# A change to a kernel

A Trainium2 kernel in raw Bass. Each change is traced through the code before it is run; then its result is given, and at the end why.

## The inputs

The reference program's inputs, by name, type and shape:

~~~text
L0_attn_x: float32 [4, 1024, 256]
L0_attn_W_xproj: float32 [130, 256]
L0_attn_dt_bias: float32 [2]
L0_attn_A_log: float32 [2]
L0_attn_D: float32 [2]
L0_ffn_w1: float32 [256, 1024]
L0_ffn_b1: float32 [1024]
L0_ffn_w2: float32 [1024, 256]
L0_ffn_b2: float32 [256]
L1_attn_Wqkv: float32 [256, 768]
L1_attn_bqkv: float32 [768]
L1_attn_Wout: float32 [256, 256]
L1_attn_bout: float32 [256]
L1_attn_omega: float32 [2, 16, 16, 32]
L1_attn_quad_nodes: float32 [2]
L1_attn_quad_weights: float32 [2]
L1_ffn_router_w: float32 [8, 256]
L1_ffn_expert_bias: float32 [8]
L1_ffn_w1: float32 [8, 512, 256]
L1_ffn_w3: float32 [8, 512, 256]
L1_ffn_w2: float32 [8, 256, 512]
L1_ffn_sw1: float32 [2, 512, 256]
L1_ffn_sw3: float32 [2, 512, 256]
L1_ffn_sw2: float32 [2, 256, 512]
~~~

## The kernel

This version passes the check below. Parts that the changes do not touch are left out, as marked.

~~~python
from contextlib import ExitStack
import numpy as np
import concourse.bass as bass
from concourse import mybir
F32 = mybir.dt.float32
I32 = mybir.dt.int32
ALU = mybir.AluOpType
ACT = mybir.ActivationFunctionType
AX = mybir.AxisListType
P = 128
BATCH, SEQ, D = 4, 1024, 256
KD = D // P
CHUNK = 128
STEPS = SEQ // CHUNK
# ... lines 15 to 21 left out
EXPERTS, SHARED, TOPK, HID = 8, 2, 2, 512
HM = HID // P
F32R = mybir.dt.float32r
WCOLS = 2 * KD * HID + HM * D
W1AT, W3AT, W2AT = 0, KD * HID, 2 * KD * HID
TILES = STEPS * BATCH
SLOT = 256
EC = 1024
GROUPS = (TILES * P * TOPK - EXPERTS) // SLOT + EXPERTS
SLOTS = GROUPS * SLOT
PARTS = ((0, 0), (0, 1), (1, 0))
ZERO_DMAS = 13
XW = D + 4
ZERO_ROWS = SLOTS // (ZERO_DMAS * P)
SPARE = SLOT
PRIMED = 1
def prime(eng, sems):
    for sem in sems:
        eng.sem_inc(sem, PRIMED)
class Chain:
    def __init__(self, eng, sem, per_turn):
        self.eng, self.sem, self.per_turn, self.base, self.n = eng, sem, per_turn, 0, 0
# ... lines 44 to 47 left out
    def mark(self, ins):
        ins.then_inc(self.sem, 1)
        self.n += 1
    def wait(self):
        self.eng.wait_ge(self.sem, self.base + self.n)
# ... lines 53 to 68 left out
def wait(eng, sem, value):
    if not isinstance(value, int) or value > 0:
        eng.wait_ge(sem, value)
# ... lines 72 to 97 left out
QKT_AT = XTS_AT + 2 * KD * TOK * 4
# ... lines 99 to 106 left out
    def at(name, shape, offset, dt=F32):
        return nc.alloc_sbuf_tensor_at(prefix + name, shape, dt, offset=base + offset)
    def sb(name, shape, dt=F32):
        size = -(-4 * int(np.prod(shape[1:])) // 32) * 32
        span = next(sp for sp in spans if sp[0] + size <= sp[1])
        span[0] += size
        return at(name, shape, span[0] - size, dt)
    return at, sb
class Ahead:
    def __init__(self, nc, ctx, base):
        def at(name, shape, offset, dt=F32):
            return nc.alloc_sbuf_tensor_at("s_" + name, shape, dt, offset=base + offset)
        def sem(name):
            return ctx.enter_context(nc.semaphore("s_" + name))
# ... lines 121 to 132 left out
        self.xr = at("xr", [P, 2, BATCH, XW], XR_AT)
        self.xhl = at("xhl", [P, 2, 2, KD, TOK], XHL_AT, F32R)
        self.raw_in = [sem(f"raw_in{n}") for n in range(NCH)]
        self.x_in = [sem(f"x_in{k}") for k in range(2)]
        self.raw_hi, self.raw_lo, self.turned, self.xhi_ready, self.xlo_ready = (
            sem(n) for n in ("raw_hi", "raw_lo", "turned", "xhi_ready", "xlo_ready"))
# ... lines 139 to 145 left out
def phase_mixer(nc, x, xt, w, per_head, masks, w1, b1, w2, b2, later, ident, x2, xg, zeros_done, arow, drow,
# ... lines 147 to 152 left out
    with ExitStack() as ctx:
        at, sb = placed(nc, ahead.base, "b_", [[AFTER_BQ, ZZ_AT], [RAW_AT, XHL_AT], [AFTER_XHL, nc.sbuf_usable_end - ahead.base]])
        held = []
        def sem(name):
            held.append(nc.alloc_semaphore(name="b_" + name))
            return held[-1]
# ... lines 159 to 190 left out
        xr = at("xr", [P, 2, BATCH, D], QKT_AT)
# ... lines 192 to 198 left out
        after = at("after", [P, NB * P], SQ_AT)
# ... lines 200 to 220 left out
        s = {n: sem(n) for n in names if n != "stored"}
        s["stored"] = x2_stored
        xt_in = [sem(f"xt_in{k}") for k in range(2)]
        first_in = [sem(f"first_in{n}") for n in range(STEPS)]
        xr_in = [sem(f"xr_in{k}") for k in range(2)]
        block = ctx.enter_context(nc.Block())
        MASKS = 16 * 4
        LAST = STEPS - 1
# ... lines 229 to 238 left out
        def flat(ap):
            return ap.rearrange("p k n -> p (k n)")
# ... lines 241 to 263 left out
        def _(sp):
# ... lines 265 to 273 left out
            def store_sums(part):
                lo, hi = NB * parts[part].start, NB * parts[part].stop
                sp.wait_ge(s["rows_out"], 2 * part + 1)
                sp.dma_start(arow.rearrange("c (n l) -> (c n) l", l=P)[lo:hi], turned_rows[0:hi - lo, part, 0]).then_inc(s["rows_stored"], 16)
                sp.wait_ge(s["rows_stored"], 32 * part + 16)
            def store_growth(part):
                lo, hi = NB * parts[part].start, NB * parts[part].stop
                sp.wait_ge(s["rows_out"], 2 * part + 2)
# ... lines 282 to 285 left out
            sp.dma_start(xr[:, 0], x[0]).then_inc(xr_in[0], 16)
            sp.dma_start(w1raw, flat(w1)).then_inc(s["raw_in0"], 16)
# ... lines 288 to 295 left out
            sp.dma_start(w2raw, flat(w2)).then_inc(s["raw_in1"], 16)
            sp.dma_start(xr[:, 1], x[1]).then_inc(xr_in[1], 16)
# ... lines 298 to 301 left out
            def body(i, k):
                more = has_ssd(i) and (not isinstance(i, int) or i + 2 < STEPS)
                if more:
# ... lines 305 to 310 left out
                    sp.dma_start(xr[:, k], x[i + 2]).then_inc(xr_in[k], 16)
# ... lines 312 to 319 left out
                if is_(i, NEXT - 1):
                    sp.wait_ge(s["w_lo"], 2)
                    sp.dma_start(w2raw[:, 0:WQ], flat(wqkv)).then_inc(s["next_in"], 16)
                    sp.dma_start(w2raw[:, WQ:WQ + WO], flat(wout)).then_inc(s["next_in"], 16)
# ... lines 324 to 327 left out
                    sp.wait_ge(s["stored"], PRIMED + 16)
                    sp.dma_start(x0[:], x2[0]).then_inc(x0_in, 16)
                if ends_ffn(i) and not is_(i, STEPS + 1):
                    sp.wait_ge(s["out_ready"], PRIMED + i - 1)
                    sp.dma_start(x2[i - 2], out[:]).then_inc(s["stored"], 16)
                if is_(i, NEXT):
                    sp.wait_ge(s["next_lo"], 1)
                    sp.dma_start(omr, flat(omega)).then_inc(s["omega_in"], 16)
            turns(sp, body)
        @block.gpsimd
        def _(gp):
# ... lines 339 to 342 left out
            def clear(n):
                gp.dma_start(cleared[n], zeros[:]).then_inc(zeros_done, 16)
# ... lines 345 to 377 left out
        def _(pe):
# ... lines 379 to 449 left out
            def body(i, k):
                more = has_ssd(i) and (not isinstance(i, int) or i + 1 < STEPS)
                for m in range(MT):
# ... lines 453 to 472 left out
                    if second(i) and m == 2:
                        decay_rows(1)
                        pe.wait_ge(s["dec_ready"], 4)
                        pe.wait_ge(s["rows_out"], 4)
# ... lines 477 to 525 left out
            def sums_of(part):
# ... lines 527 to 529 left out
                pe.transpose(ps[0:n_rows, O + 1, 0:P], af, ids[:]).then_inc(s["rows_turned"], 1)
# ... lines 531 to 533 left out
            def decay_rows(part):
                n_rows = NB * (parts[part].stop - parts[part].start)
                pe.wait_ge(s["dec_ready"], 2 * part + 1)
                pe.wait_ge(s["rows_out"], 2 * part + 1)
                pe.transpose(ps[0:n_rows, O + 1, P:2 * P], dec[:, 0, parts[part]].rearrange("p c n -> p (c n)"), ids[:]).then_inc(s["rows_turned"], 1)
# ... lines 539 to 550 left out
        def _(act):
# ... lines 552 to 575 left out
            def apply_fed(i):
                if ends_ffn(i) and not is_(i, STEPS + 1):
                    act.wait_ge(s["scales_ready"], i + 1)
                    act.wait_ge(s["stored"], PRIMED + 16 * (i - 2))
# ... lines 580 to 585 left out
            def body(i, k):
                more = has_ssd(i) and (not isinstance(i, int) or i + 1 < STEPS)
                for m in range(MT):
# ... lines 589 to 605 left out
                    if is_(i, NEXT) and m == 2:
                        act.wait_ge(s["next_in"], 32)
                        act.activation(flat(wq[:, 0]), w2raw[:, 0:WQ], ACT.Copy)
                        act.activation(flat(wo[:, 0]), w2raw[:, WQ:WQ + WO], ACT.Copy).then_inc(s["next_hi"], 1)
                    if is_(i, STEPS - 1) and m in (4, 5):
                        next_high(m - 4)
                    if is_(i, STEPS) and m == MT - 1:
                        act.wait_ge(s["omega_scaled"], 1)
                        act.activation(flat(om[:, 0]), omr, ACT.Copy).then_inc(s["omega_hi"], 1)
# ... lines 615 to 650 left out
            act.activation(flat(w1s[:, 0]), w1raw, ACT.Copy).then_inc(s["w1_hi"], 1)
# ... lines 652 to 655 left out
            act.activation(flat(w2s[:, 0]), w2raw, ACT.Copy).then_inc(s["w2_hi"], 1)
# ... lines 657 to 659 left out
        def _(ve):
# ... lines 661 to 664 left out
            ve.tensor_scalar(spare[:], spare[:], SPARE - 1, TILES * P, ALU.bitwise_and, ALU.bitwise_or).then_inc(s["zeros_set"], 1)
# ... lines 666 to 692 left out
            def rows_out(part, n):
                steps = parts[part].stop - parts[part].start
                ve.wait_ge(s["rows_turned"], 2 * part + n + 1)
                ve.tensor_copy(turned_rows[0:steps * NB, part, n], ps[0:steps * NB, O + 1, n * P:(n + 1) * P]).then_inc(s["rows_out"], 1)
# ... lines 697 to 789 left out
            def next_low():
                ve.wait_ge(s["next_hi"], 1)
                ve.tensor_tensor(flat(wq[:, 1]), w2raw[:, 0:WQ], flat(wq[:, 0]).bitcast(F32), ALU.subtract)
                ve.tensor_tensor(flat(wo[:, 1]), w2raw[:, WQ:WQ + WO], flat(wo[:, 0]).bitcast(F32), ALU.subtract).then_inc(s["next_lo"], 1)
# ... lines 794 to 833 left out
            def body(i, k):
# ... lines 835 to 852 left out
                if second(i):
                    rows_out(1, 0)
                    ve.wait_ge(s["w2_hi"], 1)
                    ve.tensor_tensor(flat(w2s[:, 1]), w2raw, flat(w2s[:, 0]).bitcast(F32), ALU.subtract).then_inc(s["w_lo"], 1)
# ... lines 857 to 897 left out
            ve.tensor_tensor(flat(w1s[:, 1]), w1raw, flat(w1s[:, 0]).bitcast(F32), ALU.subtract).then_inc(s["w_lo"], 1)
# ... lines 899 to 903 left out
def phase_attention(nc, x2, bout, masks, x3, routed_w, wlo, ps, ids, rows_out, x2_stored, x3_stored, early, x0, fc, ahead, shared_w):
    with ExitStack() as ctx:
        at, sb = placed(nc, ahead.base, "c_", [[WHL_AT + 8 * KB, WHL_AT + 24 * KB], [WHL_AT + 32 * KB, WHL_AT + 48 * KB],
                                               [AFTER_XHL, nc.sbuf_usable_end - ahead.base], [AFTER_BQ, ZZ_AT + BATCH * D * 4]])
        def sem(name):
            return ctx.enter_context(nc.semaphore("c_" + name))
        wq, wo, om = next_weights(early)
        tri = ahead.tri
        xr = x0
# ... lines 913 to 935 left out
        eraw_in = [sem(f"eraw_in{k}") for k in range(2)]
        elo_out = sem("elo_out")
        ehi_ready = sem("ehi_ready")
        elo_ready = sem("elo_ready")
# ... lines 940 to 944 left out
        s = {n: sem(n) for n in names if n != "stored"}
# ... lines 946 to 950 left out
        LAST = STEPS - 1
# ... lines 952 to 1010 left out
        def _(sp):
            prime(sp, [s[n] for n in ("out_ready", "stored")])
            sp.dma_start(tri[:], masks[0]).then_inc(s["weights_in"], 16)
            sp.dma_start(bo[:], bout.partition_broadcast(P)).then_inc(s["weights_in"], 16)
            sp.dma_start(xr[:], x2[1]).then_inc(s["x_in"], 16)
# ... lines 1016 to 1019 left out
            def body(i):
                if is_step(i + 2) and (not isinstance(i, int) or i + 2 < STEPS):
                    sp.wait_ge(s["x_done"], x_index(i, "FT", 1) + 1)
                    sp.dma_start(xr[:], x2[i + 2]).then_inc(s["x_in"], 16)
# ... lines 1024 to 1026 left out
                if is_step(i - 1) and not last_rows(i):
                    sp.wait_ge(s["out_ready"], PRIMED + i)
                    sp.dma_start(x3[i - 1], out[:]).then_inc(s["stored"], 16)
                if isinstance(i, int) and i == LAST - 1:
                    sp.wait_ge(s["stored"], PRIMED + 16 * 2)
                    for n in range(2):
                        sp.dma_start(ahead.xr[:, n, :, 0:D], x3[n]).then_inc(ahead.x_in[n], 16)
# ... lines 1034 to 1046 left out
        def _(gp):
            def split_expert_weights(i, chunks):
                for c in chunks:
# ... lines 1050 to 1056 left out
                    gp.dma_start(wlo[:, bass.ds(n * EC, EC)], elo[:].bitcast(F32)).then_inc(elo_out, 16)
# ... lines 1058 to 1115 left out
        def _(pe):
# ... lines 1117 to 1121 left out
            def x_step(i, name, a, n):
# ... lines 1123 to 1131 left out
                if name == "FT":
                    if a == 0:
                        pe.wait_ge(s["x_in"], 16 * step)
# ... lines 1135 to 1156 left out
                elif name == "BC":
                    for b in range(BATCH):
                        mm = pe.transpose(ps[:, xp, b * P:(b + 1) * P], cr[:, b, 8 * a:8 * (a + 1), :], ids[:])
# ... lines 1160 to 1189 left out
            def turn_keys(n, u):
                wait(pe, "kr_ready", n)
                for b in range(BATCH):
                    mm = pe.transpose(ps[:, KT, b * P:(b + 1) * P], kf[:, u % 4, b * P:(b + 1) * P], ids[:])
# ... lines 1194 to 1218 left out
            def turn_shared_rows():
                pe.wait_ge(ahead.x_in[0], 16)
                pe.wait_ge(s["clip_done"], PAIRS_ALL)
                for kd in range(KD):
                    for b in range(BATCH):
                        mm = pe.transpose(ps[:, FB + kd, b * P:(b + 1) * P], ahead.xr[:, 0, b, kd * P:(kd + 1) * P], ids[:])
# ... lines 1225 to 1241 left out
        def _(act):
# ... lines 1243 to 1277 left out
            def normalise(i):
                act.wait_ge(s["stats_ready"], i)
                act.wait_ge(x2_stored, PRIMED + 16 * STEPS)
                act.wait_ge(s["stored"], PRIMED + 16 * (i - 1))
# ... lines 1282 to 1284 left out
            def body(i):
                for t in range(PAIRS):
# ... lines 1287 to 1303 left out
                    if 1 <= t <= EPER and (not isinstance(i, int) or 1 <= i < LAST):
                        expert_high(i, t - 1)
                    if isinstance(i, int) and i == LAST and 2 <= t < 4:
# ... lines 1307 to 1309 left out
            with act.Fori(2, LAST) as i:
                body(i)
            body(LAST)
            body(STEPS)
        @block.vector
        def _(ve):
# ... lines 1316 to 1434 left out
            def body(i):
# ... lines 1436 to 1440 left out
                for t in range(PAIRS):
# ... lines 1442 to 1469 left out
                    if isinstance(i, int) and i == LAST and 4 <= t < 6:
                        shared_low(t - 4)
                    if last_rows(i) and t == 4:
                        split_shared_rows()
            body(0)
            body(1)
            with ve.Fori(2, LAST) as i:
# ... lines 1477 to 1483 stand in the diff
            return ctx.enter_context(nc.sbuf_tensor("d_" + name, shape, dt))
        def sem(name):
            return ctx.enter_context(nc.semaphore("d_" + name))
        whl, tri, xr, xhl = ahead.whl, ahead.tri, ahead.xr, ahead.xhl
        fence = sb("fence", [P, (AFTER_XHL - WHL_AT) // 4])
        ones = nc.alloc_sbuf_tensor_at("d_ones", [P, P], F32, offset=ahead.base + ONES_AT)
# ... lines 1490 to 1493 left out
        z = rows_out
        names = ("consts_in", "iota_set", "xt_ready", "logits_done", "lg_ready",
                 "h_done", "silu_done", "g_ready", "ghi_ready", "glo_ready", "g_used", "z_ready", "paid", "stage_in", "staged",
                 "last_ready", "last_out", "kept_out", "diff_ready", "ex_ready", "sel_ready", "sums_done", "sums_read", "routed", "own")
        s = {n: sem(n) for n in names}
        s["stored"] = xs_stored
        s["raw_hi"], s["raw_lo"], s["turned"], s["xhi_ready"], s["xlo_ready"] = (
            ahead.raw_hi, ahead.raw_lo, ahead.turned, ahead.xhi_ready, ahead.xlo_ready)
# ... lines 1502 to 1507 stand in the diff
        LAST = STEPS - 1
        ROWS = 16 * BATCH * TOPK
        T, H, O = 0, 2, 6
        BIG = 3.0e38
        assert W3AT == CC and W2AT == 2 * CC
        whlf = whl[:].rearrange("p t e n -> p t (e n)")
        spare = lambda e, lo, n: wall[:, e, lo:lo + n]
        both = wall[:].rearrange("p e n -> p (e n)")
# ... lines 1516 to 1518 left out
        stage = both[:, 6 * WCOLS:6 * WCOLS + 2 * BATCH * XW].rearrange("p (k b d) -> p k b d", k=2, b=BATCH)
        used = [0]
        def small(*shape):
# ... lines 1522 to 1526 left out
            assert used[0] <= WCOLS
            flat_ = wall[:, 3, lo:lo + n]
# ... lines 1529 to 1533 left out
        lg, cand, oh0, oh1, incl, tmp = (small(TILES, E) for _ in range(6))
        ohs = (oh0, oh1)
        m_ = small(2, TILES)
        idx, ex = small(TILES), small(TILES)
        tot, cum = small(E, TILES), small(E, TILES)
        cnt, cnti = small(6, E), small(E).bitcast(I32)
        te, tf = small(GROUPS + 1, E), small(GROUPS + 1)
        posf, prob = small(TOPK, TILES), small(TOPK, TILES)
# ... lines 1542 to 1547 left out
        def rows_of(n):
            return xr[:, n, :, 0:D] if n < 2 else rows[:, n - 2]
# ... lines 1550 to 1552 left out
        def _(sp):
            def load_rows(n):
                sp.dma_start(rows[:, n - 2], x3[n]).then_inc(rows_in[n - 2], 16)
            def load_expert(e):
                sp.dma_start(wall[:, e], routed_w[:, e]).then_inc(wall_in, 16)
            for dst, src in ((rws, rw), (rbs, rb.partition_broadcast(P)), (ones[:], masks[2])):
# ... lines 1559 to 1561 left out
            sp.wait_ge(x3_stored, PRIMED + 16 * (STEPS - 1))
            load_rows(STEPS - 2)
            sp.wait_ge(s["last_out"], 1)
            sp.dma_start(x3[STEPS - 1], z[:]).then_inc(x3_stored, 16)
            sp.wait_ge(x3_stored, PRIMED + 16 * STEPS)
            load_rows(STEPS - 1)
            for e in range(3):
                load_expert(e)
            sp.wait_ge(s["raw_lo"], NCH)
            for n in range(2):
                sp.dma_start(stage[:, n, :, 0:D], x3[n]).then_inc(s["stage_in"], 16)
            load_expert(7)
            for i in range(LAST):
                k = i % 2
                sp.wait_ge(s["z_ready"], i + 1)
                sp.dma_start(xs[i], z[:]).then_inc(s["stored"], 16)
                if i + 2 < STEPS:
                    sp.dma_start(xr[:, k, :, 0:D], x3[i + 2]).then_inc(x_in[k], 16)
                if i == 1:
                    sp.wait_ge(s["xhi_ready"], i + 3)
                    sp.wait_ge(s["routed"], 1)
                    load_expert(3)
                if i == 2:
                    for e in range(SHARED):
                        sp.dma_start(shared_hl[:, e], whl[:, :, e].bitcast(F32)).then_inc(s["kept_out"], 16)
                if i == 3:
                    sp.wait_ge(s["xlo_ready"], i + 3)
                    load_expert(4)
                if i == 4:
                    sp.wait_ge(s["staged"], 2 * ROWS)
                    load_expert(6)
                if i == 5:
                    sp.wait_ge(s["xlo_ready"], LAST)
                    load_expert(5)
            sp.wait_ge(x_in[LAST % 2], 16 * (LAST // 2 + 1))
            sp.dma_start(xs[LAST], xr[:, LAST % 2, :, 0:D]).then_inc(s["stored"], 16)
            sp.wait_ge(s["kept_out"], 16 * SHARED)
        @block.gpsimd
        def _(gp):
            gp.iota(ioti, [[1, E]], channel_multiplier=0).then_inc(s["iota_set"], 1)
            gp.iota(gidxi, [[SLOT, GROUPS + 1]], channel_multiplier=0).then_inc(s["iota_set"], 1)
            gp.iota(rowi, [[P, STEPS], [SEQ, BATCH]], channel_multiplier=1).then_inc(s["iota_set"], 1)
            gp.wait_ge(zeros_done, 16 * ZERO_DMAS)
            gp.wait_ge(s["routed"], 1)
            n_paid = 0
            def scatter(i, src, done):
                gp.tensor_copy(src[:, :, D:XW], pay[:, i * BATCH:(i + 1) * BATCH, :]).then_inc(s["paid"], 1)
                gp.wait_ge(s["paid"], n_paid)
                for b in range(BATCH):
                    for k in range(TOPK):
                        t = i * BATCH + b
                        gp.indirect_dma_start(xg, bass.IndirectOffsetOnAxis(ap=pos[:, k, t:t + 1], axis=0), src[:, b, :], None).then_inc(done, 16)
            for i in (2, 3, 0, 4, 1, 5, 6, 7):
                n_paid += 1
                if i < 2:
                    gp.wait_ge(s["stage_in"], 32)
                    scatter(i, stage[:, i], s["staged"])
                else:
                    gp.wait_ge(x_in[i % 2], 16 * (i // 2 + 1))
                    scatter(i, xr[:, i % 2], scattered[i % 2])
# ... lines 1622 to 1627 stand in the diff
                for kd in range(KD):
                    for b in range(BATCH):
                        mm = pe.transpose(ps[:, T + kd, b * P:(b + 1) * P], src[:, b, kd * P:(kd + 1) * P], ids[:])
                mm.then_inc(s["turned"], 1)
            def turn_for_logits(n):
                if n < 2:
                    pe.wait_ge(x_in[n], 16)
# ... lines 1635 to 1649 left out
            def sums():
                pe.wait_ge(s["sel_ready"], 1)
                sel = tmp.rearrange("p t e -> p (t e)")
                pe.matmul(ps[:, T, 0:TILES * E], tri[:], sel, start=True, stop=True)
                pe.matmul(ps[:, T + 1, 0:TILES * E], ones[:], sel, start=True, stop=True).then_inc(s["sums_done"], 1)
# ... lines 1655 to 1698 left out
            in_turns(pe, LAST, body)
            for m in range(NM - 2, NM):
                down(LAST - 1, m)
        @block.scalar
        def _(act):
# ... lines 1704 to 1733 left out
            def last_normalise():
                act.wait_ge(s["last_ready"], 1)
                act.wait_ge(x3_stored, PRIMED + 16 * (STEPS - 1))
                for b in range(BATCH):
                    last = act.activation(z[:, b, :], last_z[:, b, :], ACT.Identity, bias=last_small[:, 5, b:b + 1], scale=last_small[:, 3, b:b + 1])
                last.then_inc(s["last_out"], 1)
            copy_turned(0)
            high(2)
            in_turns(act, LAST, body)
        @block.vector
        def _(ve):
            V = ve
            ch = Chain(ve, s["own"], 0)
            by_e = lambda ap: ap.unsqueeze(1).to_broadcast([P, TILES, E])
            by_t = lambda ap: ap.unsqueeze(2).to_broadcast([P, TILES, E])
# ... lines 1749 to 1770 left out
            def chosen(k):
                ch.link(V.tensor_reduce(idx, cand, AX.X, ALU.min))
                ch.link(V.tensor_tensor(ohs[k], by_e(iota), by_t(idx), ALU.is_equal))
                if k == 0:
                    ch.mark(V.tensor_copy(pay[:, :, 0].bitcast(I32), rowi.rearrange("p i b -> p (i b)")))
                    ch.mark(V.tensor_copy(pay[:, :, 1], idx))
# ... lines 1777 to 1780 left out
            def probabilities():
# ... lines 1782 to 1785 left out
                ch.mark(V.tensor_tensor(pay[:, :, 2], prob[:, 0], prob[:, 1], ALU.subtract))
                ch.mark(V.tensor_copy(pay[:, :, 3], prob[:, 1]))
            def running_counts():
                ve.wait_ge(s["sums_done"], 1)
                ch.mark(V.tensor_copy(incl, ps[:, T, 0:TILES * E].rearrange("p (t e) -> p t e", e=E)))
                V.tensor_copy(tot, ps[:, T + 1, 0:TILES * E].rearrange("p (t e) -> p e t", e=E)).then_inc(s["sums_read"], 1)
# ... lines 1792 to 1795 left out
            last = cum[:, :, TILES - 1]
            def expert_counts():
                ch.mark(V.tensor_copy(cnt[:, 0, 0:1], last[:, 0:1]))
                ch.link(V.tensor_tensor(cnt[:, 0, 1:E], last[:, 1:E], last[:, 0:E - 1], ALU.subtract))
                ch.link(V.tensor_scalar(cnti, cnt[:, 0], float(SLOT - 1), None, ALU.add))
                ch.link(V.tensor_scalar(cnti, cnti, SLOT.bit_length() - 1, SLOT.bit_length() - 1, ALU.logical_shift_right, ALU.logical_shift_left))
# ... lines 1802 to 1806 left out
            def groups_of_experts():
# ... lines 1808 to 1810 left out
                ch.mark(V.tensor_scalar(tile_expert[:], tf, float(E - 1), None, ALU.min))
                ch.mark(V.tensor_scalar(tile_expert_f[:], tf, float(E - 1), None, ALU.min))
            def places():
# ... lines 1814 to 1819 left out
                ch.link(V.tensor_scalar(pos[:], posf, -1.0, None, ALU.add))
                ve.sem_inc(s["routed"], 1)
            def output(i, k, before):
                ve.wait_ge(s["g_used"], NM * (i + 1))
                if not isinstance(i, int) or i >= 2:
                    ve.wait_ge(scattered[k], ROWS * before)
                ve.wait_ge(x3_stored, PRIMED + 16 * STEPS)
                wait(ve, s["stored"], 16 * i)
                for half in range(2):
                    bb = slice(2 * half, 2 * half + 2)
                    last_ = ve.tensor_tensor(z[:, bb], ps[:, O + half, :].rearrange("p (b d) -> p b d", b=2), xr[:, k, bb, 0:D], ALU.add)
                last_.then_inc(s["z_ready"], 1)
            def body(j, k):
                i = 2 * j + k
                zeroth, first = is_turn(j, k, 0), is_turn(j, k, 1)
                for m in range(NM):
# ... lines 1836 to 1875 left out
                    elif m == 5 and not zeroth and not is_turn(j, k, LAST - 1):
# ... lines 1877 to 1890 left out
                rsqrt(ch, v, r, t_, last_smalli)
                ve.tensor_tensor(nb, mean, r, ALU.mult).then_inc(s["last_ready"], 1)
            low(2)
            ve.wait_ge(s["iota_set"], 3)
            ve.wait_ge(s["consts_in"], 16 * 3)
            ch.mark(V.tensor_copy(iota, ioti))
# ... lines 1897 to 1903 stand in the diff
            return ctx.enter_context(nc.sbuf_tensor("e_" + name, shape, dt))
# ... lines 1905 to 1911 stand in the diff
        slot_is = sb("slot_is", [P, GROUPS, SB])
        xhl = sb("xhl", [P, 2, 2, KD, SLOT], F32R)
        act_h = sb("act_h", [P, HM, SLOT])
        g = sb("g", [P, HM, SLOT])
        ghl = sb("ghl", [P, HM, 2, SLOT], F32R)
        y = sb("y", [P, 2, SB, D])
        ghl7 = sb("ghl7", [P, 4, 2, TOK], F32R)
        rows7 = sb("rows7", [P, BATCH, D])
        stats = sb("stats", [P, TILES + BATCH, 6])
        small = sb("small", [P, 6, TILES + BATCH])
        smalli = sb("smalli", [P, TILES + BATCH], I32)
        three_halves = sb("three_halves", [P, TILES // 2])
        def on_wall(name, shape, offset, dt=F32):
            assert offset + 4 * int(np.prod(shape[1:])) <= WALL_BYTES
            return nc.alloc_sbuf_tensor_at("f_" + name, shape, dt, offset=ahead.base + offset)
        x = on_wall("x", [P, TILES, D], 0)
        o = on_wall("o", [P, TILES, D], 32 * KB)
# ... lines 1929 to 1931 left out
        z7 = rows_out
        act7 = act_h[:].rearrange("p (a b) n -> p a (b n)", a=2)
        g7 = g[:].rearrange("p (a b) n -> p a (b n)", a=2)
        names = ("rows7_in", "turned7", "xhi7", "xlo7", "h7_done", "silu7_done", "g7_ready", "ghi7_ready", "glo7_ready", "g7_used",
                 "x7_in", "z7_ready", "ln_own", "gp_own", "guess_ready", "const_set", "scales_ready", "last_scales", "by_act", "by_gp", "by_dve", "out_stored")
        f = {n: sem("f_" + n) for n in names}
        rows_in = [sem(f"rows_in{k}") for k in range(STEPS)]
        shared_up_in = [sem(f"shared_up_in{k}") for k in range(SHARED)]
        shared_down_in = [sem(f"shared_down_in{k}") for k in range(SHARED)]
# ... lines 1941 to 1950 stand in the diff
        QC = WCOLS // NQ
        assert W2AT == 2 * QC
        T, H, O = 0, 2, 6
        part = [slice(q * QC, (q + 1) * QC) for q in range(NQ)]
        NM = SHARED * HM
        ALL_H = HM * GROUPS
# ... lines 1957 to 1959 left out
        ACT_ROWS, GP_ROWS = (0, 1, 2, 4, 5), (3, 6, 7)
        def expert_of(eng, i):
            return eng.value_load(tile_expert[0:1, bass.ds(i, 1)], min_val=0, max_val=EXPERTS - 1)
        @block.sync
        def _(sp):
            def up_low(e, k):
# ... lines 1966 to 1973 stand in the diff
                    e = expert_of(sp, i + 1)
                    wait(sp, s["h_done"], HM * i)
                    up_low(e, 1 - k)
                    wait(sp, s["g_used"], HM * i)
                    down_low(e, 1 - k)
                if not isinstance(i, int) or i + 2 < GROUPS:
                    sp.wait_ge(s["turned"], i + 1)
                    sp.dma_start(xr[:, k], xgv[i + 2]).then_inc(x_in[k], 16)
                if is_turn(j, k, 0):
                    sp.dma_start(paid[:], xgv[:, :, :, D:XW].rearrange("n p b d -> p n b d")).then_inc(s["paid_in"], 16)
                if is_turn(j, k, GROUPS - 3):
                    sp.dma_start(rows7[:], last_x3).then_inc(f["rows7_in"], 16)
            in_turns(sp, GROUPS, body)
            def shared_up(n):
                k = SLOT_OF[n]
                sp.wait_ge(s["h_done"], HM * (GROUPS - 1 + n))
                sp.dma_start(whl[:, k, :, 0:W2AT].bitcast(F32), shared_hl[:, n, :, 0:W2AT]).then_inc(shared_up_in[n], 16)
            def shared_down(n):
                k = SLOT_OF[n]
                sp.wait_ge(s["g_used"], HM * (GROUPS - 1 + n))
                sp.dma_start(whl[:, k, :, W2AT:WCOLS].bitcast(F32), shared_hl[:, n, :, W2AT:WCOLS]).then_inc(shared_down_in[n], 16)
            def store(i):
                n = P if i % 2 == 0 else P - P // BATCH
                sp.dma_start(out_rows[i][0:n], o[0:n, bb(i)]).then_inc(f["out_stored"], 16)
# ... lines 1998 to 2002 left out
            sp.wait_ge(scattered, 16 * SB * GROUPS)
            for i in range(STEPS):
                sp.dma_start(x[:, bb(i)], xs_rows[i]).then_inc(rows_in[i], 16)
                if i == 3:
                    shared_down(1)
            sp.dma_start(x7[:], last_xs).then_inc(f["x7_in"], 16)
# ... lines 2009 to 2015 left out
            sp.dma_start(last_out, o7[:]).then_inc(f["out_stored"], 16)
            sp.wait_ge(f["out_stored"], 16 * (STEPS + 1))
        @block.gpsimd
        def _(gp):
            gp.wait_ge(wall_in, 16 * EXPERTS)
            def high(e, k):
                gp.tensor_copy(whl[:, k, 0, part[2]], wall[:, e, part[2]]).then_inc(s["whi_gp"], 1)
            def add_rows(i, k):
                gp.wait_ge(s["y_ready"], i + 1)
                wait(gp, scattered, 16 * SB * i)
                for b in range(SB):
                    gp.indirect_dma_start(xs, bass.IndirectOffsetOnAxis(ap=slot_id[:, i, b:b + 1], axis=0), y[:, k, b, :], None,
                                          compute_op=ALU.add).then_inc(scattered, 16)
# ... lines 2029 to 2033 left out
                    high(e, 1 - k)
                if not is_turn(j, k, 0):
                    add_rows(i - 1, 1 - k)
            first = expert_of(gp, 0)
            gp.wait_ge(up_lo_in[0], 16)
            high(first, 0)
            gp.wait_ge(s["whi_gp"], 1)
            gp.tensor_tensor(whl[:, 0, 1, part[2]], wall[:, first, part[2]], whl[:, 0, 0, part[2]].bitcast(F32), ALU.subtract).then_inc(down_lo_in[0], 16)
            gp.wait_ge(xs_stored, 16 * STEPS)
            for i in range(GROUPS):
                body(i // 2, i % 2)
            add_rows(GROUPS - 1, (GROUPS - 1) % 2)
            gp.memset(three_halves[:], 1.5).then_inc(f["const_set"], 1)
            gp.wait_ge(f["const_set"], 1)
            root = Chain(gp, f["gp_own"], 0)
            def newton(h):
                tt = slice(h * HALF * BATCH, (h + 1) * HALF * BATCH)
# ... lines 2051 to 2069 left out
            gp.wait_ge(scattered, 16 * SB * GROUPS)
        @block.scalar
        def _(act):
            act.wait_ge(wall_in, 16 * EXPERTS)
            def high(e, k):
                act.activation(whl[:, k, 0, part[1]], wall[:, e, part[1]], ACT.Copy).then_inc(s["whi_act"], 1)
            def output(i, k):
                act.wait_ge(s["g_used"], HM * (i + 1))
                act.wait_ge(s["slot_ready"], 1)
                for b in range(SB):
                    last = act.activation(y[:, k, b], ps[:, O + k, b * D:(b + 1) * D], ACT.Copy, scale=slot_pf[:, bass.ds(SB * i + b, 1)])
# ... lines 2081 to 2083 left out
            def body(j, k):
                i = 2 * j + k
                last = is_turn(j, k, GROUPS - 1)
                for m in range(HM):
# ... lines 2088 to 2090 left out
                    act.activation(act_h[:, m], ps[:, H + m, 0:SLOT], ACT.Silu).then_inc(s["silu_done"], 1)
                    if m == 2 and not is_turn(j, k, 0):
                        wait(act, scattered, 16 * SB * (i - 1))
# ... lines 2094 to 2107 left out
            for m in range(NM):
# ... lines 2109 to 2117 left out
                if m == 0:
                    act.wait_ge(scattered, 16 * SB * (GROUPS - 2))
# ... lines 2120 to 2123 left out
        def _(pe):
            def turn(k, i, rows_in):
                pe.wait_ge(x_in[k], 16 * rows_in)
                wait(pe, s["xlo_ready"], i - 1)
                for kd in range(KD):
                    for b in range(SB):
                        mm = pe.transpose(ps[:, T + k, kd * SLOT + b * P:kd * SLOT + (b + 1) * P], xr[:, k, b, kd * P:(kd + 1) * P], ids[:])
                mm.then_inc(s["turned"], 1)
            def turn7():
                pe.wait_ge(f["rows7_in"], 16)
                for kd in range(KD):
                    for b in range(BATCH):
                        mm = pe.transpose(ps[:, T + kd, b * P:(b + 1) * P], rows7[:, b, kd * P:(kd + 1) * P], ids[:])
# ... lines 2137 to 2167 left out
            def down(i, k, m, turn_of=None):
# ... lines 2169 to 2175 left out
                for b in range(SB):
# ... lines 2177 to 2181 left out
            def body(j, k):
                i = 2 * j + k
                for m in range(HM):
# ... lines 2185 to 2194 left out
                    for w, at in enumerate((W1AT, W3AT)):
                        for q in range(3 * KD):
                            kd, (xp, wp) = q // 3, PARTS[q % 3]
                            lo = at + kd * HID + m * P
                            mm = pe.matmul(ps[:, H + m, w * SLOT:(w + 1) * SLOT], whl[:, k, wp, lo:lo + P], xhl[:, k, xp, kd, :],
# ... lines 2200 to 2221 left out
        def _(ve):
            def high(e, k):
                ve.tensor_copy(whl[:, k, 0, part[0]], wall[:, e, part[0]]).then_inc(s["whi_dve"], 1)
# ... lines 2225 to 2243 left out
            def slots():
                ch = Chain(ve, s["slot_own"], 0)
                ve.wait_ge(s["paid_in"], 16)
                of_group = tile_expert_f[:, 0:GROUPS].unsqueeze(2).to_broadcast([P, GROUPS, SB])
# ... lines 2248 to 2253 left out
            ve.wait_ge(wall_in, 16 * EXPERTS)
            first = expert_of(ve, 0)
            high(first, 0)
            for q, ready in ((0, "whi_dve"), (1, "whi_act")):
                ve.wait_ge(s[ready], 1)
                ve.tensor_tensor(whl[:, 0, 1, part[q]], wall[:, first, part[q]], whl[:, 0, 0, part[q]].bitcast(F32), ALU.subtract).then_inc(up_lo_in[0], 8)
            x_high(0, 0)
            x_low(0, 0)
            def body(j, k):
# ... lines 2263 to 2266 left out
                for m in range(HM):
# ... lines 2268 to 2271 left out
                    ve.tensor_tensor(g[:, m], ps[:, H + m, SLOT:2 * SLOT], act_h[:, m], ALU.mult).then_inc(s["g_ready"], 1)
# ... lines 2273 to 2312 left out
            for m in range(NM):
# ... lines 2314 to 2329 left out
                if m == NM - 1:
                    scales(slice(HALF * BATCH, TILES), True)
# ... lines 2332 to 2336 left out
            for b in range(BATCH):
                ve.wait_ge(f["z7_ready"], b // 2 + 1)
                row_stats(TILES + b, z7[:, b, :])
            scales(slice(TILES, TILES + BATCH), False)
            ve.wait_ge(f["last_scales"], 1)
            for b in range(BATCH):
                t = TILES + b
                last = ve.tensor_scalar(o7[:, b, :], z7[:, b, :], small[:, 3, t:t + 1], small[:, 5, t:t + 1], ALU.mult, ALU.add)
            last.then_inc(f["by_dve"], 1)
def build_program(nc, A, out):
    def views(ap):
        return ap.rearrange("(b c p) d -> c p b d", b=BATCH, p=P)
    def in_rows(ap):
        return ap.rearrange("(c p b) d -> c p b d", b=BATCH, p=P)
    x2, x3 = (nc.dram_tensor(n, [TILES * P, D], F32, kind="Internal").ap() for n in ("x2", "x3"))
    arow = nc.dram_tensor("arow", [STEPS, BATCH * HEADS0 * P], F32, kind="Internal").ap()
    drow = nc.dram_tensor("drow", [STEPS, 2, BATCH * HEADS0 * P // 2], F32, kind="Internal").ap()
    xs = nc.dram_tensor("xs", [TILES * P + SPARE, D], F32, kind="Internal").ap()
    xg = nc.dram_tensor("xg", [SLOTS, XW], F32, kind="Internal").ap()
    wlo = nc.dram_tensor("wlo", [P, EXPERTS * WCOLS], F32, kind="Internal").ap()
    shared_hl = nc.dram_tensor("shared_hl", [P, SHARED, 2, WCOLS], F32, kind="Internal").ap()
    flat = lambda ap: ap.rearrange("b t d -> (b t) d")
    with ExitStack() as ctx:
        def sb(name, shape, dt=F32, ctx=ctx):
            return ctx.enter_context(nc.sbuf_tensor(name, shape, dt))
        wall_in = ctx.enter_context(nc.semaphore("wall_in"))
        zeros_done = ctx.enter_context(nc.semaphore("zeros_done"))
        pos = sb("pos", [P, TOPK, TILES], I32)
        pay = sb("pay", [P, TILES, XW - D])
        tile_expert = sb("tile_expert", [P, GROUPS + 1], I32)
        tile_expert_f = sb("tile_expert_f", [P, GROUPS + 1])
        ids = sb("ident", [P, P])
        rows_out = sb("rows_out", [P, BATCH, D])
        x2_stored, x3_stored, xs_stored, x0_in = (ctx.enter_context(nc.semaphore(n)) for n in ("x2_stored", "x3_stored", "xs_stored", "x0_in"))
        ps = ctx.enter_context(nc.psum_tensor("ps", [P, 8, 512], F32))
        ahead = Ahead(nc, ctx, nc.sbuf_base)
        with ExitStack() as front:
            with ExitStack() as place:
                first_rows = sb("first_rows", [P, STEPS - 2, KD, TOK], ctx=place)
            early = sb("early", [P, 2 * KD * 3 * D + 2 * KD * D + 2 * PAIRS * P], F32R, ctx=front)
            x0 = sb("x0", [P, BATCH, D], ctx=front)
            fc = sb("fc", [P, 7], ctx=front)
            phase_mixer(nc, views(flat(A["x"])), A["x_t"], A["w_xproj"], A["per_head"], A["masks"],
                        A["w1"], A["b1"], A["w2"], A["b2"], A["later"], A["ident"], views(x2), xg, zeros_done, arow, drow,
                        ps, ids, rows_out, x2_stored, first_rows, early, x0, x0_in, fc, A["nodes"], A["weights"], A["wqkv"], A["wout"], A["bqkv"], A["omega"], ahead)
            phase_attention(nc, views(x2), A["bout"], A["masks"], views(x3), A["expert_w"], wlo,
# ... lines 2383 to 2393 stand in the diff
    import concourse.bacc as bacc
    from concourse.bass_utils import run_bass_kernel_spmd
    def rows_first(w):
        return w.reshape(-1, P, w.shape[-1]).transpose(1, 0, 2)
    def expert_weights(w1, w3, w2):
        def part(w):
# ... lines 2400 to 2419 left out
    arrays = {
# ... lines 2421 to 2424 left out
        "masks": np.stack([k[:, None] <= k[None, :], k[:, None] > k[None, :], np.ones((P, P), bool)]).astype(np.float32),
# ... lines 2426 to 2434 left out
        "expert_w": expert_weights(*map(np.asarray, (L1_ffn_w1, L1_ffn_w3, L1_ffn_w2))),
# ... lines 2436 to 2442 left out
~~~

## The check

Each version is built for the chip and then run in the instruction-level simulator with its race detector on. The run must end, and the outputs must be finite and agree with the reference within bounds. A version can fail by a data race, a semaphore race, a deadlock, NaN or inf, wrong values, a read of memory that it has not written, or a refusal by the build. The simulator fills memory that was never written with NaN and refuses most reads of bytes that still belong to an earlier tile.

## Change 1, to the kernel above

~~~diff
--- before.py
+++ after.py
@@ -1477,7 +1477,7 @@
                 body(i)
             body(LAST)
             body(STEPS)
-def phase_shared(nc, x3, x3_stored, xs_stored, ps, ids, rows_out, sw, rw, rb, masks, xs, routed_w, wall, wall_in, pos, pay, tile_expert, tile_expert_f, zeros_done, xg, ahead, shared_hl):
+def phase_shared(nc, x3, x3_stored, xs_stored, ps, ids, rows_out, sw, rw, rb, masks, xs, routed_w, wall, wall_in, pos, pay, tile_expert, tile_expert_f, zeros_done, xg, ahead, shared_hl, x_next, x_next_in):
     E = EXPERTS
     with ExitStack() as ctx:
         def sb(name, shape, dt=F32):
@@ -1502,6 +1502,7 @@
         x_in, raw_in = ahead.x_in, ahead.raw_in
         rows_in = [sem(f"rows_in{n}") for n in range(2, STEPS)]
         scattered = [sem(f"scattered{k}") for k in range(2)]
+        assert nc.sbuf_base <= nc.sbuf_usable_end - 8 * SLOT // P * XW - 32, nc.sbuf_base
         block = ctx.enter_context(nc.Block())
         NM = SHARED * HM
         PAIR = STEPS // 2
@@ -1622,6 +1623,9 @@
             gp.wait_ge(s["staged"], 2 * ROWS)
             for k in range(2):
                 gp.wait_ge(scattered[k], ROWS * (PAIR - 1))
+            rows_of_group = xg.rearrange("(n b p) d -> n p b d", p=P, b=SLOT // P)
+            for k in range(2):
+                gp.dma_start(x_next[:, k], rows_of_group[k]).then_inc(x_next_in[k], 16)
         @block.tensor
         def _(pe):
             def transposes(src):
@@ -1897,7 +1901,7 @@
             ch.mark(V.tensor_copy(gidx, gidxi))
             in_turns(ve, LAST, body)
             output(LAST - 1, 0, PAIR - 1)
-def phase_experts(nc, wall, wall_in, wlo, tile_expert, tile_expert_f, ps, ids, xg, xs, xs_stored, ahead, shared_hl, last_x3, last_xs, last_out, xs_rows, out_rows, rows_out):
+def phase_experts(nc, wall, wall_in, wlo, tile_expert, tile_expert_f, ps, ids, xg, xs, xs_stored, ahead, shared_hl, last_x3, last_xs, last_out, xs_rows, out_rows, rows_out, xr, x_in):
     SB = SLOT // P
     with ExitStack() as ctx:
         def sb(name, shape, dt=F32):
@@ -1905,7 +1909,6 @@
         def sem(name):
             return ctx.enter_context(nc.semaphore("e_" + name))
         whl = sb("whl", [P, 2, 2, WCOLS], F32R)
-        xr = sb("xr", [P, 2, SB, XW])
         paid = sb("paid", [P, GROUPS, SB, XW - D])
         slot_id = sb("slot_id", [P, GROUPS, SB], I32)
         slot_p = sb("slot_p", [P, GROUPS, SB])
@@ -1941,10 +1944,10 @@
         names = ("turned", "whi_dve", "whi_act", "whi_gp", "xhi_ready", "xlo_ready", "h_done", "silu_done", "g_ready",
                  "ghi_ready", "glo_ready", "g_used", "y_ready", "slot_ready", "slot_own", "paid_in")
         s = {n: sem(n) for n in names}
-        x_in = [sem(f"x_in{k}") for k in range(2)]
         scattered = sem("scattered")
         up_lo_in = [sem(f"up_lo_in{k}") for k in range(2)]
         down_lo_in = [sem(f"down_lo_in{k}") for k in range(2)]
+        assert nc.sbuf_base <= nc.sbuf_usable_end - 8 * SLOT // P * XW - 32, nc.sbuf_base
         block = ctx.enter_context(nc.Block())
         xgv = xg.rearrange("(n b p) d -> n p b d", p=P, b=SB)
         NQ = 3
@@ -1966,8 +1969,6 @@
                 sp.dma_start(whl[:, k, 1, 0:W2AT].bitcast(F32), wlo[:, bass.ds(e * WCOLS, W2AT)]).then_inc(up_lo_in[k], 16)
             def down_low(e, k):
                 sp.dma_start(whl[:, k, 1, W2AT:WCOLS].bitcast(F32), wlo[:, bass.ds(e * WCOLS + W2AT, WCOLS - W2AT)]).then_inc(down_lo_in[k], 16)
-            for k in range(2):
-                sp.dma_start(xr[:, k], xgv[k]).then_inc(x_in[k], 16)
             def body(j, k):
                 i = 2 * j + k
                 if not is_turn(j, k, GROUPS - 1):
@@ -2383,11 +2384,13 @@
                             ps, ids, rows_out, x2_stored, x3_stored, early, x0, fc, ahead, A["shared_w"])
         with ExitStack() as inner:
             wall = sb("wall", [P, EXPERTS, WCOLS], ctx=inner)
+            x_next = nc.alloc_sbuf_tensor_at("x_next", [P, 2, SLOT // P, XW], F32, offset=nc.sbuf_usable_end - 8 * SLOT // P * XW - 32)
+            x_next_in = [ctx.enter_context(nc.semaphore(f"x_next_in{k}")) for k in range(2)]
             phase_shared(nc, views(x3), x3_stored, xs_stored, ps, ids, rows_out, A["shared_w"], A["router_w"], A["router_b"], A["masks"],
-                         views(xs[0:TILES * P]), A["expert_w"], wall, wall_in, pos, pay, tile_expert, tile_expert_f, zeros_done, xg, ahead, shared_hl)
+                         views(xs[0:TILES * P]), A["expert_w"], wall, wall_in, pos, pay, tile_expert, tile_expert_f, zeros_done, xg, ahead, shared_hl, x_next, x_next_in)
             phase_experts(nc, wall, wall_in, wlo, tile_expert, tile_expert_f, ps, ids, xg, xs, xs_stored, ahead, shared_hl,
                           views(x3)[STEPS - 1], views(xs[0:TILES * P])[STEPS - 1], views(flat(out))[STEPS - 1],
-                          in_rows(xs[0:TILES * P]), in_rows(flat(out)), rows_out)
+                          in_rows(xs[0:TILES * P]), in_rows(flat(out)), rows_out, x_next, x_next_in)
 def kernel(L0_attn_x, L0_attn_W_xproj, L0_attn_dt_bias, L0_attn_A_log, L0_attn_D, L0_ffn_w1, L0_ffn_b1, L0_ffn_w2, L0_ffn_b2,
            L1_attn_Wqkv, L1_attn_bqkv, L1_attn_Wout, L1_attn_bout, L1_attn_omega, L1_attn_quad_nodes, L1_attn_quad_weights,
            L1_ffn_router_w, L1_ffn_expert_bias, L1_ffn_w1, L1_ffn_w3, L1_ffn_w2, L1_ffn_sw1, L1_ffn_sw3, L1_ffn_sw2):
~~~

### Trace

1. The diff, hunk by hunk.
 - `phase_shared` takes `x_next, x_next_in`.
 - An assert on `nc.sbuf_base` is added before its Block.
 - Its gpsimd program gains two DMAs, xg groups 0 and 1 to `x_next[:, k]`, each adding 16 to `x_next_in[k]`.
 - `phase_experts` takes `xr, x_in` as parameters. Its own `xr` buffer and its own `x_in` semaphores go.
 - The same assert is added before its Block.
 - The two opening SP loads of `xr[:, k]` go.
 - `build_program` places `x_next` near the top of SBUF, creates two semaphores in the outer context, and passes both to the two phases.

2. Size and shape of the new buffer. `8 * SLOT // P * XW` is evaluated left to right: 2048 // 128 = 16, and 16 * 260 = 4160. The tensor `[P, 2, SLOT // P, XW]` in F32 has 2*2*260*4 = 4160 bytes per partition, so it ends 32 bytes below `sbuf_usable_end`. The removed `xr` was `[P, 2, SB, XW]` with SB = 2, which is the same shape. `rows_of_group[k]` is [128, 2, 260] in p, b, d order, and `x_next[:, k]` is [128, 2, 260]. There is no cast, and both sides are DRAM or SBUF, so the queue is legal.

3. Does the experts phase still fit below `x_next`?
 - Outer tensors: pos 256, pay 512, tile_expert 160, tile_expert_f 160, ident 512, rows_out 4096, total 5696.
 - wall is 8*3072*4 = 98304, giving 104000. whl is 49152, giving 153152. paid is 39*2*4*4 = 1248, giving 154400. Three slot arrays of 320 after padding give 155360.
 - xhl 8192, act_h 4096, g 4096, ghl 8192 and y 4096 give 184032. ghl7 16384 (with TOK as 512) and rows7 4096 give 204512. stats 864, small 864, smalli 160 and three_halves 64 give 206464.
 - The Trainium skill's SBUF page gives about 208 KiB usable, 212992 bytes. Less 4192 that is 208800, leaving 2336 bytes if the base starts near zero. Independently, the old stack held 4160 bytes more for `xr`, so the new demand exceeds the old by only 32 bytes. The assert holds on these figures.

4. Does the shared phase fit? Its stack holds wall, the fence from WHL_AT to AFTER_XHL, and tensors in left-out lines 1490 to 1493. The total cannot be formed, so the assert here rests on unseen lines. The printed lines do show economy: `small` and `stage` live inside wall, and `ones` is placed at a fixed offset. This stays a residual risk, with nothing printed that makes it fail.

5. Do bytes of `x_next` belong to someone else? The mixer and attention may place tensors up to `sbuf_usable_end`. Their Blocks precede `phase_shared`, whose own wall already reuses the earlier `early` and `x0` area. The new writes come at the very end of the shared Block. Within the shared and experts phases, stack tensors stay below `x_next` by the two asserts. The `on_wall` tensors stay within WALL_BYTES of `ahead.base`. The suspicion closes for the printed allocations.

6. Are the xg rows final when gpsimd reads them? ROWS = 16*4*2 = 128. The scatter order is 2, 3, 0, 4, 1, 5, 6, 7.
 - Turns 0 and 1 use `staged`: 2 * 128 = 256, waited by `gp.wait_ge(s["staged"], 2 * ROWS)`.
 - Turns 2, 4, 6 add 3 * 128 = 384 to `scattered[0]`, and turns 3, 5, 7 add 384 to `scattered[1]`. The wait is `ROWS * (PAIR - 1)` = 384 on each.
 - These are the full totals, so no later increment can stand in for a missing one. The new DMAs are written after the loop holding these waits, on the same engine.

 The DMA page of the Trainium skill says sharing a queue does not order DMAs, and the full completion count does. Here the full counts are awaited.

7. Are the padding rows of groups 0 and 1 written? SLOTS = 39 * 256 = 9984, and 13 * 128 * 6 = 9984, so the clears cover all slots. `gp.wait_ge(zeros_done, 16 * ZERO_DMAS)` stands before the first scatter. No read of unwritten DRAM follows.

8. Can the loads cross the Block boundary in flight? No `wait_ge` in the shared phase names `x_next_in`. The semaphores and destination outlive the phase: the semaphores are in outer `ctx`, and the buffer is not on the phase's stack. `wall_in` already works this way, and the semaphore `zeros_done` crosses phases too: its gpsimd-issued DMAs are started in the mixer and awaited in the shared phase. The descriptors' DRAM source also stays unwritten: experts adds into `xs`, not `xg`, while `paid` only reads xg.

9. Consumer and counts. `turn` waits `x_in[k] >= 16 * rows_in`, then PE transposes `xr[:, k, b, ...]`.
 - Group 0: x_in[0] reaches 16 from gpsimd. PE turns it and marks `turned` = 1. SP at i = 0 waits `turned` >= 1 and loads group 2, bringing the semaphore to 32.
 - Group 1: x_in[1] at 16, `turned` = 2, then SP loads group 3.
 - Middle, i = 20: SP waits `turned` >= 21 and loads group 22 as the twelfth load of slot 0, 192.
 - Last, i = 36: it loads group 38, the twentieth load of slot 0, 320.

 The counts equal those with the removed SP loads.

10. Is x_in now met by different increments? The gpsimd +16 and SP's first +16 are separated by PE's wait for 16 and `turned`. Only one load per slot is in flight, so the warned case of two DMAs sharing a semaphore does not arise. The destination overwrite has the same chain: gpsimd write complete, PE read, then SP write. The skill's advice that a DMA semaphore be 0 at first use is met, since nothing primes `x_next_in`.

11. Neighbours of the removed SP block: no wait went with it. SP starts directly with `up_low` work, which needs none of the rows. PE cannot wait for ever, since the gpsimd loads depend only on scatters that the old program already awaited. Two semaphores replace two, now live one phase earlier. The full count of the shared phase is not printed.

12. Weighing. The riskiest new access is the early read of xg by gpsimd. It is closed by the full waits on `staged` and on both `scattered` semaphores, after `zeros_done`. The handover to PE is closed by `pe.wait_ge(x_in[k], 16 * rows_in)`. What remains is the shared phase's space assert over left-out allocations, with no printed evidence against it. A pass is expected.

Verdict before the run: it passes the check (chance of passing: 88 in 100).

### Result

The version was refused by the build.

~~~text
AssertionError: SBUF tensor x_next_7220 offset=225176 not aligned to 32
  line 2444, in kernel: build_program(nc, aps, out)
  line 2387, in build_program: x_next = nc.alloc_sbuf_tensor_at("x_next", [P, 2, SLOT // P, XW], F32, offset=nc.sbuf_usable_end - 8 * SLOT // P * XW - 32)
~~~

## Trying a fix

The message says that `x_next` is placed at offset 225176, which is not a multiple of 32. The offset is `nc.sbuf_usable_end - 8 * SLOT // P * XW - 32`. The buffer takes 4160 bytes, so with the 32 subtracted the usable end works out at 229368. The size is 130 * 32, but the end leaves 24 over, and subtracting 32 keeps that remainder. The change set this off with its placement line in `build_program`. A repair can round the start down after the size is subtracted, and both new asserts must guard that same start. Rounding gives 225184, and the buffer ends at 229344, below the end. One helper serves all three places, so the guarded boundary cannot drift from the real one.

~~~diff
--- before.py
+++ after.py
@@ -36,4 +36,6 @@
 SPARE = SLOT
 PRIMED = 1
+def x_next_at(nc):
+    return (nc.sbuf_usable_end - 8 * SLOT // P * XW) // 32 * 32
 def prime(eng, sems):
     for sem in sems:
@@ -1503,5 +1505,5 @@
         rows_in = [sem(f"rows_in{n}") for n in range(2, STEPS)]
         scattered = [sem(f"scattered{k}") for k in range(2)]
-        assert nc.sbuf_base <= nc.sbuf_usable_end - 8 * SLOT // P * XW - 32, nc.sbuf_base
+        assert nc.sbuf_base <= x_next_at(nc), nc.sbuf_base
         block = ctx.enter_context(nc.Block())
         NM = SHARED * HM
@@ -1948,5 +1950,5 @@
         up_lo_in = [sem(f"up_lo_in{k}") for k in range(2)]
         down_lo_in = [sem(f"down_lo_in{k}") for k in range(2)]
-        assert nc.sbuf_base <= nc.sbuf_usable_end - 8 * SLOT // P * XW - 32, nc.sbuf_base
+        assert nc.sbuf_base <= x_next_at(nc), nc.sbuf_base
         block = ctx.enter_context(nc.Block())
         xgv = xg.rearrange("(n b p) d -> n p b d", p=P, b=SB)
@@ -2385,5 +2387,5 @@
         with ExitStack() as inner:
             wall = sb("wall", [P, EXPERTS, WCOLS], ctx=inner)
-            x_next = nc.alloc_sbuf_tensor_at("x_next", [P, 2, SLOT // P, XW], F32, offset=nc.sbuf_usable_end - 8 * SLOT // P * XW - 32)
+            x_next = nc.alloc_sbuf_tensor_at("x_next", [P, 2, SLOT // P, XW], F32, offset=x_next_at(nc))
             x_next_in = [ctx.enter_context(nc.semaphore(f"x_next_in{k}")) for k in range(2)]
             phase_shared(nc, views(x3), x3_stored, xs_stored, ps, ids, rows_out, A["shared_w"], A["router_w"], A["router_b"], A["masks"],
~~~

The start becomes a multiple of 32 and the 4160 bytes end 24 bytes below the usable end. Both asserts compare the stack with the buffer's real start. No wait, count or transfer changes. The refusal came before either assert was reached, so a lack of space in the shared phase, whose allocations are partly left out, may have been hidden. The waits on the scatters and the handover to PE look complete, so a pass is likely. Chance of passing: 87 in 100.

The patched version stopped with an error in the simulator.

~~~text
RuntimeError: Attempt to update semaphore #156 x_next_in0 but it's being used by a software dma
~~~

### A second try, on top of the first

The run shows that the alignment fault is gone: the build passes, and another fault that it hid now shows. The simulator refuses an update of `x_next_in0` because a software DMA uses that semaphore. The change issues the first loads with `gp.dma_start(x_next[:, k], rows_of_group[k])`, a software DMA, and they add 16 to `x_next_in[k]`. In `phase_experts` the same semaphore is `x_in[k]`, and `sp.dma_start(xr[:, k], xgv[i + 2])` adds to it from SP, a hardware queue. A repair can keep to one kind of queue per semaphore. Splitting it would alter the counts of `turn`, whose calls are left out. Issuing the early loads from SP keeps every count, but SP must then be ordered after the full counts of `staged` and both `scattered` semaphores.

~~~diff
--- before.py
+++ after.py
@@ -1599,4 +1599,10 @@
             sp.wait_ge(x_in[LAST % 2], 16 * (LAST // 2 + 1))
             sp.dma_start(xs[LAST], xr[:, LAST % 2, :, 0:D]).then_inc(s["stored"], 16)
+            sp.wait_ge(s["staged"], 2 * ROWS)
+            for k in range(2):
+                sp.wait_ge(scattered[k], ROWS * (PAIR - 1))
+            rows_of_group = xg.rearrange("(n b p) d -> n p b d", p=P, b=SLOT // P)
+            for k in range(2):
+                sp.dma_start(x_next[:, k], rows_of_group[k]).then_inc(x_next_in[k], 16)
             sp.wait_ge(s["kept_out"], 16 * SHARED)
         @block.gpsimd
@@ -1626,7 +1632,4 @@
             for k in range(2):
                 gp.wait_ge(scattered[k], ROWS * (PAIR - 1))
-            rows_of_group = xg.rearrange("(n b p) d -> n p b d", p=P, b=SLOT // P)
-            for k in range(2):
-                gp.dma_start(x_next[:, k], rows_of_group[k]).then_inc(x_next_in[k], 16)
         @block.tensor
         def _(pe):
~~~

Every printed increment of `x_next_in` now comes from SP, as for `ahead.x_in`, which SP also raises in two phases. The waits name the full totals of 256 and 384, and gpsimd reaches its scatters only after `zeros_done`, so xg is final. The scatters need only loads that SP has issued earlier, so the new waits should not deadlock. The counts in the experts phase are untouched. A use of `x_in` or `xg` in a left-out line remains a small risk. Chance of passing: 88 in 100.

The patched version passed the check.

The pass confirms that the aligned start, the asserts and SP as issuer together cure both faults for the check; the patched version was not run on a chip. It gives up gpsimd as issuer but keeps the early loads. "both new asserts must guard that same start" is too strong: the old bound, 225176, was stricter. "need only loads" is false: the scatters also wait for `routed` and `zeros_done`. The second message does not name the instruction that makes the refused update; SP's loads are the only other printed ones that raise `x_next_in0`.

## Why change 1 failed

The first rule is the builder's, and the message is its source: a tensor placed by `alloc_sbuf_tensor_at` as `x_next` is here starts at a multiple of 32 bytes. The SBUF page of the Trainium skill gives a different rule, a multiple of the element size, which the refused start meets for F32. Subtracting multiples of 32 leaves a margin but aligns nothing.

The second rule is the simulator's, again from its message: a semaphore may not be updated from elsewhere while it is being used by a software DMA. The change met it through the parameter `x_in`, which joined gpsimd's loads to SP's on one semaphore. Waiting for one load before the next keeps the counts apart, but does not make the two kinds of queue one.

Before the change, `xr` came from `sb`, so no start was computed by hand, and the printed loads that raised the experts' `x_in` were all issued by SP.

On a chip. The build refuses this version, so no program exists and nothing reaches a chip.

The trace in hindsight. Step 2 worked out 4160 bytes, noted that the buffer "ends 32 bytes below `sbuf_usable_end`", and judged shape, dtype and queue, but never the start offset. `placed` rounds each size with `// 32) * 32`, and its printed callers pass `nc.sbuf_usable_end - ahead.base` only as the end of a span. Nothing printed shows that end to be a multiple of 32.

Step 10 asked whether different increments now meet on `x_in`. It looked at their order and at the value at first use, and not at the kind of DMA behind each. The precedents in step 8, `wall_in` and `zeros_done`, show a semaphore that crosses a Block, but no printed line raises either from both gpsimd and SP. The counts of step 9 hold, and the patched version keeps them.

Step 3 took 212992 as the ceiling with a base near zero. The message implies an end of 229368, and the base is not printed, so its spare 2336 bytes is unsupported. Its comparison with the old stack, 32 bytes more, does hold for the failing version. Step 4 named a space assert as the remaining risk; both asserts held in the patched version, with a bound 8 bytes higher.

To carry over. When a change places an SBUF tensor at a hand-computed offset, especially one counted down from `nc.sbuf_usable_end`, check that the start is rounded to 32 bytes. Subtracting multiples of 32 from an end of unknown remainder does not align it. When a DMA moves to another engine, check also that a semaphore used by software DMAs from gpsimd is updated by nothing else, such as a hardware DMA from SP, however well the counts agree.
